# A change to a kernel

A Trainium2 kernel in Tile. Each change is traced through the code before it is run; then its result is given, and at the end why.

## The inputs

From the reference program:

~~~python
kernel_name = 'mk_flamingo_gated_d4_seqx_r8_5b54b5'
~~~

The reference program's inputs, by name, type and shape:

~~~text
x: float32 [32, 128, 128]
ctx_2048: float32 [32, 128, 256]
itok_Bx1_68_817: int32 [32, 1]
mask_BxS2_ik0: int32 [32, 128]
mask_BxS2_if0: int32 [32, 128]
g_xattn: float32 [4]
g_ffn: float32 [4]
L0_xattn_b: float32 [128]
L0_ffn_w1_w: float32 [512, 128]
L0_ffn_w1_s: float32 [512]
L0_ffn_w2_w: float32 [512, 128]
L0_ffn_w2_s: float32 [512]
L0_ffn_h1_w: float32 [512, 512]
L0_ffn_h1_s: float32 [512]
L0_ffn_h2_w: float32 [512, 512]
L0_ffn_h2_s: float32 [512]
L0_ffn_w3_w: float32 [128, 512]
L0_ffn_w3_s: float32 [128]
L1_xattn_w_qkv: float32 [384, 128]
L1_xattn_w_proj: float32 [128, 128]
L1_xattn_b_proj: float32 [128]
L1_ffn_g1: float32 [128]
L1_ffn_g2: float32 [128]
L1_ffn_w_down: float32 [128, 64]
L1_ffn_wq: float32 [64, 64]
L1_ffn_wk: float32 [64, 64]
L1_ffn_wv: float32 [64, 64]
L1_ffn_w_up: float32 [64, 128]
L1_ffn_router_w: float32 [128, 8]
L1_ffn_w1: float32 [8, 128, 256]
L1_ffn_w2: float32 [8, 256, 128]
L1_ffn_w3: float32 [8, 128, 256]
L2_xattn_b: float32 [1]
L2_ffn_gamma: float32 [128]
L2_ffn_beta: float32 [128]
L2_ffn_Wg: float32 [8, 128]
L2_ffn_bg: float32 [8]
L2_ffn_W1: float32 [8, 512, 128]
L2_ffn_b1: float32 [8, 512]
L2_ffn_W2: float32 [8, 128, 512]
L2_ffn_b2: float32 [8, 128]
L3_xattn_W_in: float32 [128, 128]
L3_xattn_b_in: float32 [128]
L3_xattn_g_res: float32 [128]
L3_xattn_g_init: float32 [256]
L3_ffn_w_gate: float32 [512, 128]
L3_ffn_w_up: float32 [512, 128]
L3_ffn_w_down: float32 [128, 512]
~~~

## The kernel

This version passes the check below. Parts that the changes do not touch are left out, as marked.

~~~python
import math
from contextlib import ExitStack
from itertools import chain
import ml_dtypes
import numpy as np
import concourse.bass as bass
import concourse.tile as tile
from concourse import mybir
from concourse._compat import with_exitstack
F32 = mybir.dt.float32
F32R = mybir.dt.float32r
BF = mybir.dt.bfloat16
# ... lines 13 to 18 left out
P = 128
NB = 4
E = 8
SLOTS = 512
CAP = 4096
D = 128
EPS = 1e-5
MORE = (2 * CAP - E) // SLOTS
BLOCKS = E * CAP // SLOTS + MORE + 1
MAGIC = 12582912.0
class _Cols:
    def __init__(self, **widths):
        self.at, self.n = {}, 0
        for name, w in widths.items():
            self.at[name] = (self.n, w)
            self.n += w
    def __call__(self, t, name, parts=slice(None)):
        a, w = self.at[name]
        return t[parts, a : a + w]
CST = _Cols(
# ... lines 39 to 42 left out
COL = _Cols(
    s1=4, s2=4, h1s=4, h2s=4, w3s=1, g1=1, g2=1, gamma=1, beta=1, g_res=1, b=1,
)
ROW = _Cols(g_init=128, b_proj=128, b_in=128, bg=8, gates=8, b=1)
W0 = _Cols(w1=512, w2=512, h1=2048, h2=2048, w3=512)
WA = _Cols(qkv=384, proj=128, down=64, q=64, qs=64, k=64, ks=64, v=64, up=128, router=8)
# ... lines 49 to 72 left out
):
    nc = tc.nc
    B = x.shape[0]
    NG = B // NB
    cp = ctx.enter_context(tc.tile_pool(name="const", bufs=1))
    row = cp.tile([P, ROW.n], F32, name="row")
# ... lines 79 to 83 left out
    col = cp.tile([P, COL.n], F32, name="col")
# ... lines 85 to 87 left out
    dram = ctx.enter_context(tc.tile_pool(name="stacks", bufs=1, space=DRAM))
    xs = []
# ... lines 90 to 100 left out
    wa = cp.tile([P, WA.n], F32, name="wa")
# ... lines 102 to 109 left out
    ones = CST(cst, "ones")
# ... lines 111 to 113 left out
    ones_row = ones[0:1, :]
# ... lines 115 to 119 left out
    n_units_seen, n_avs = [0], [0]
    bias0 = cp.tile([P, B], F32, name="bias0")
# ... lines 122 to 124 left out
    bias2 = cp.tile([P, B], F32, name="bias2")
# ... lines 126 to 134 left out
    with tc.tile_pool(name="prep", bufs=1) as pp, tc.tile_pool(name="prep_ps", bufs=2, space=PSUM) as ppp:
        for name, bias in (("bias0", bias0), ("bias2", bias2)):
# ... lines 137 to 139 left out
            tp = ppp.tile([3 * B, P], BF, tag="tp", name=f"tp_{name}")
# ... lines 141 to 154 left out
        sq = pool.tile([P, NB, D], F32, tag="scr", name="sq")
# ... lines 156 to 159 left out
    def layernorm(pool, a, tag="y", bufs=None, halves=False):
        s = pool.tile([P, NB], F32, tag="st", name="s")
        nc.vector.tensor_reduce(s, a, AX.X, ALU.add)
        nc.vector.tensor_scalar(s, s, -1.0 / D, None, ALU.mult)
        xc = pool.tile([P, NB, D], F32, tag="scr", name="xc")
        nc.vector.tensor_tensor(xc, a, bc(s), ALU.add)
        r = rms_scale(pool, xc)
        y = pool.tile([P, NB, D], F32, tag=tag, name="y", bufs=bufs)
        if halves:
            for e in range(2):
                nc.vector.tensor_tensor(
                    y[:, :, 64 * e : 64 * (e + 1)].rearrange("p b (h d) -> p b h d", d=8),
                    xc.rearrange("p b (h e d) -> p e b h d", e=2, d=8)[:, e],
                    r[:, :, None, None].to_broadcast([P, NB, 8, 8]), ALU.mult,
                )
        else:
            nc.vector.tensor_tensor(y, xc, bc(r), ALU.mult)
        return y
    def transposed(psum, a, n=D, bufs=None):
        tp = psum.tile([P, NB, P], F32, tag="tp", name="tp", bufs=bufs)
        for b in range(NB):
            nc.tensor.transpose(tp[:n, b, :], a[:, b, :], ident)
        return tp[:n]
    def flat(a):
        return a.rearrange("p b s -> p (b s)")
    def add_gated(xg, i, res):
        nc.vector.scalar_tensor_tensor(flat(xg), flat(res), gates[:, i : i + 1], flat(xg), ALU.mult, ALU.add)
    def augmented(pool, src, H, dv, tag, engine):
        va = pool.tile([P, NB, H, dv + 1], F32, tag=tag, name=tag, bufs=3)
        engine(va[:, :, :, 0:dv], src.rearrange("p b (h d) -> p b h d", h=H))
        nc.gpsimd.memset(va[:, :, :, dv : dv + 1], 1.0)
        return va
    def parts_of(pool, src, H, name, query, scale=None):
        n = src.shape[0]
        d = n // H
        hml = pool.tile([P, 3, NB * P], BF, tag="hml", name="hml")[:n]
        whole = pool.tile([P, NB * P], F32, tag="whole", name="whole", bufs=1)[:n]
        rest = pool.tile([P, NB * P], F32, tag="rest", name="rest", bufs=1)[:n]
        if scale is None:
            nc.scalar.copy(whole, src)
        else:
            nc.scalar.mul(whole, src, scale)
        nc.gpsimd.tensor_copy(hml[:, 0], whole)
        nc.vector.tensor_tensor(rest, whole, hml[:, 0], ALU.subtract)
        nc.gpsimd.tensor_copy(hml[:, 1], rest)
        nc.vector.tensor_tensor(hml[:, 2], rest, hml[:, 1], ALU.subtract)
        if query:
            t = dram.tile([d, 3, H, NB * P], BF, name=name)
            for c in range(3):
                nc.sync.dma_start(out=t[:, c].rearrange("d h n -> h d n"), in_=hml[:, c])
        else:
            t = dram.tile([H, d, 3, 3 * NB * P], BF, name=name)
            nc.sync.dma_start(
                out=t.rearrange("h d a n -> (h d) a n"),
# ... lines 214 to 248 stand in the diff
                        out=dst.rearrange("p m b k -> p (m b k)"),
                        in_=src[:, None, :].to_broadcast([3 * self.d, 3, 4 * NB * P]),
                    )
                else:
                    src = parts.rearrange("(h e) d a (c n) -> e (d a c) h n", e=self.halves, n=NB * P)[e]
# ... lines 254 to 260 stand in the diff
                    in_=rows[:, None, :].to_broadcast([3, 4, NB * P]),
# ... lines 262 to 273 stand in the diff
                self.turn(self.AHEAD)
                next(before, None)
# ... lines 276 to 281 stand in the diff
            place = self.place.pop(0)
            ready = bool(self.afters)
            for do in to_finish + place:
                do()
            to_finish.clear()
            if len(self.todo) > ahead:
                self.todo[0][0]()
            if self.last:
                _, products, after = self.last
                products()
                if after:
# ... lines 293 to 316 stand in the diff
            if n_keys == 1:
                return [[(2 * bp, 0), (2 * bp + 1, 0)]]
            return [[(2 * bp + i, 0), (2 * bp + i, 1)] for i in range(2)]
        def product(dst, stat, mov, b, start, whole):
            n = r.halves
            for h in range(4):
                for e in range(n):
                    rows = slice(0, P if whole and e == n - 1 else 96)
# ... lines 325 to 328 left out
        def unit(u):
            state = {}
            def maxima(bp):
                if bp == 0:
                    if u not in loaded:
                        loaded[u] = r.loads(g, q, keys, u)
                    if u + 1 < n_units:
# ... lines 336 to 342 stand in the diff
                    sc = psum.tile([P, 2, 512], F32, tag="sc", name="sc", bufs=2)
                    for i, (b, c) in enumerate(halves):
                        if causal:
                            nc.tensor.matmul(
                                sc[:, i].rearrange("p (h k) -> p h k", h=4), lhsT=ident_b,
                                rhs=CBF(cbf, "causal")[:, None, :].to_broadcast([P, 4, P]),
                                start=True, stop=False, skip_group_check=True,
                            )
                        product(sc[:, i], dq, ks[c], b, not causal, False)
# ... lines 352 to 368 left out
            def placed(negp, dq):
                tp = psum.tile([48, P], BF, tag="tp", name="tpn")
                nc.tensor.transpose(tp, negp.rearrange("p c x -> p (c x)"), ident_b)
                rows = pool.tile([48, P], BF, tag="mrows", name="mrows")
                nc.vector.tensor_copy(rows, tp)
                first = 4 * (r.halves - 1)
                nc.sync.dma_start(
                    out=dq[96:99, first : first + 4].rearrange("p h b q -> p (h b) q"), in_=rows
                )
            def weights(bp):
                dq, ks = loaded[u]
                state[bp] = []
                for halves in tiles_of(bp):
# ... lines 382 to 388 stand in the diff
                        nc.gpsimd.affine_select(
                            out=heads, in_=heads, pattern=[[0, 8], [1, P]], compare_op=ALU.is_ge, fill=0.0,
                            base=0, channel_multiplier=-1,
                        )
                    state[bp].append((halves, w))
# ... lines 394 to 400 stand in the diff
                        for h in range(4):
                            nc.tensor.matmul(
                                av[32 * h : 32 * h + dv + 1, b * P : (b + 1) * P],
                                lhsT=values[c][:, b, 4 * u + h, :], rhs=w[:, i, h, :],
                                start=c == 0, stop=c == n_keys - 1,
                            )
                ot = pool.tile([P, NB, P], F32, tag="ot", name="ot", bufs=1)
                nc.scalar.copy(flat(ot), av)
                to_finish.append(lambda: normalized(ot))
            def normalized(ot):
                tp = psum.tile([P, NB, 4, 32], F32, tag="tp", name="tpo")
# ... lines 412 to 425 left out
    class Routes:
        def __init__(self, keep, name):
            self.name = name
            self.slot = keep.tile([P, NG, 2, NB], I32, name=f"slot_{name}")
            self.weight = keep.tile([P, NG, 2, NB], F32, name=f"weight_{name}")
            self.total = keep.tile([P, E], BF, name=f"total_{name}")
            nc.vector.memset(self.total, 0.0)
            self.room = by_expert.pop()
        def rows(self):
# ... lines 435 to 439 left out
        def take(self, pool, psum, g, logits, rows, gate, eps):
# ... lines 441 to 473 left out
            pos = psum.tile([P, NB, E], F32, tag="tp", name="pos")
# ... lines 475 to 500 left out
            cnt = psum.tile([E, 1], F32, tag="tp", name="cnt")
# ... lines 502 to 507 left out
            pe = psum.tile([1, 2, E], F32, tag="tp", name="pe")
# ... lines 509 to 516 left out
            row = pool.tile([1, 3, n], F32, tag="row", name="row", bufs=1)
# ... lines 518 to 527 left out
        def run(self, pool, psum, weights, cols, turned, hidden, n_f, finish):
# ... lines 529 to 539 left out
            def load(i):
                block, e = static(i) if i < E else dynamic(i - E)
                w = pool.tile([P, cols.n], F32, tag="w", name="w", bufs=3)
                nc.sync.dma_start(out=w, in_=weights[e].rearrange("o p n -> (o p) n"))
                xt = pool.tile([P, SLOTS // P, D], F32, tag="xt", name="xt", bufs=3)
                ins = nc.sync.dma_start(
                    out=xt.rearrange("p c d -> p (c d)"), in_=self.room[block].rearrange("o p n -> (o p) n")
                )
                self.apart(ins, "tiles", "no two tiles share a block")
                return block, w, xt
            def first(i):
                block, w, xt = loaded.pop(i)
                xT = pool.tile([P, SLOTS], F32, tag="xT", name="xT")
                turned(xT, flat(transposed(psum, xt)))
                return block, w, hidden(w, xT)
            def second(block, w, hid):
                y = psum.tile([P, SLOTS], F32, tag="y", name="ye", bufs=1)
                w2 = cols(w, "w2").rearrange("p (f d) -> p f d", d=D)
# ... lines 558 to 566 left out
                self.apart(ins, "tiles", "no two tiles share a block")
# ... lines 568 to 570 left out
            hid, done = first(0), None
            for i in range(n):
                if i + 2 < n:
                    loaded[i + 2] = load(i + 2)
                after = first(i + 1) if i + 1 < n else None
                if done:
                    third(*done)
                done = second(*hid)
                hid = after
            third(*done)
        def fetch(self, pool, g):
            got = pool.tile([P, 2, NB, D], F32, tag="got", name="got")
            for b in range(NB):
                for k in range(2):
                    nc.gpsimd.indirect_dma_start(
                        out=got[:, k, b, :], out_offset=None, in_=self.rows(),
                        in_offset=bass.IndirectOffsetOnAxis(ap=self.slot[:, g, k, b : b + 1], axis=0),
                    )
            return got
        def add(self, g, got):
            for b in range(NB):
                for k in range(2):
                    nc.vector.scalar_tensor_tensor(
# ... lines 594 to 609 stand in the diff
        avs = []
        for i in range(bufs):
# ... lines 612 to 754 stand in the diff
                nc.vector.tensor_tensor(h, y, bc(rms_scale(pool, y)), ALU.mult)
# ... lines 756 to 762 stand in the diff
                yield
                rot = {}
# ... lines 765 to 775 stand in the diff
                        ts.append(t)
                    r = flat(ts[0])
# ... lines 778 to 799 stand in the diff
                    )
                x1 = pool.tile([P, NB, D], F32, tag="x1", name="x1", bufs=1)
                nc.vector.tensor_tensor(x1, po, y, ALU.add)
                add_gated(xs[g], 5, x1)
                yield
# ... lines 805 to 818 stand in the diff
                nc.scalar.mul(xT, tp, COL(col, "g2"))
            def swiglu(w, xT):
                hid = pool.tile([P, 2, SLOTS], F32, tag="hid", name="hid", bufs=3)
                for f in range(2):
                    fs = slice(f * P, (f + 1) * P)
                    p1 = psum.tile([P, SLOTS], F32, tag="h", name="p1", bufs=4)
                    nc.tensor.matmul(p1, lhsT=E1(w, "w1")[:, fs], rhs=xT, start=True, stop=True)
                    p3 = psum.tile([P, SLOTS], F32, tag="h", name="p3", bufs=4)
                    nc.tensor.matmul(p3, lhsT=E1(w, "w3")[:, fs], rhs=xT, start=True, stop=True)
                    sil = pool.tile([P, SLOTS], F32, tag="sil", name="sil", bufs=3)
                    nc.scalar.activation(sil, p1, AF.Silu)
                    nc.vector.tensor_tensor(hid[:, f, :], p3, sil, ALU.mult)
                return hid
            def finish(yT, w, y):
                nc.scalar.copy(yT, y)
            routes1.run(pool, psum, e1_d, E1, turned, swiglu, 2, finish)
# ... lines 835 to 842 stand in the diff
                    gots[0] = routes1.fetch(pool, 0)
                if g + 1 < NG:
                    gots[g + 1] = routes1.fetch(pool, g + 1)
                routes1.add(g, gots.pop(g))
                y = layernorm(pool, xs[g], halves=True)
                yield
# ... lines 849 to 858 stand in the diff
                yield
                yn = layernorm(pool, y, tag="yn", bufs=2)
                add_gated(xs[g], 6, y)
                yield
                fT = pool.tile([P, NB, P], F32, tag="fT", name="fT", bufs=1)
                nc.vector.tensor_scalar(
                    flat(fT), flat(transposed(psum, yn)), COL(col, "gamma"), COL(col, "beta"), ALU.mult, ALU.add
                )
                pl = psum.tile([P, NB, 8], F32, tag="tp", name="pl")
                for b in range(NB):
                    nc.tensor.matmul(pl[:, b, :], lhsT=fT[:, b, :], rhs=wg, start=True, stop=False)
                    nc.tensor.matmul(
                        pl[:, b, :], lhsT=ones_row, rhs=ROW(row, "bg", slice(0, 1)), start=False, stop=True
# ... lines 872 to 878 stand in the diff
                nc.vector.tensor_scalar(xT, tp, COL(col, "gamma"), COL(col, "beta"), ALU.mult, ALU.add)
            def gelu(w, xT):
                hid = pool.tile([P, 4, SLOTS], F32, tag="hid", name="hid", bufs=3)
                for f in range(4):
                    ph = psum.tile([P, SLOTS], F32, tag="h", name="ph", bufs=4)
                    nc.tensor.matmul(
                        ph, lhsT=E2(w, "w1")[:, f * P : (f + 1) * P], rhs=xT, start=True, stop=True
                    )
                    nc.scalar.activation(hid[:, f, :], ph, AF.Gelu, bias=E2(w, "b1")[:, f : f + 1])
# ... lines 888 to 891 left out
    w3 = load_weights(ctx, W3, w3_d, W3.at, "w3")
    with ExitStack() as stack:
        pool = stack.enter_context(tc.tile_pool(name="x3", bufs=2))
        psum = stack.enter_context(tc.tile_pool(name="x3_ps", bufs=2, space=PSUM))
# ... lines 896 to 905 left out
        for g in range(NG):
# ... lines 907 to 913 left out
            for b in range(NB):
                at = g * NB + b
# ... lines 916 to 918 left out
        after = routes2.fetch(pool, 0)
        for g in range(NG):
            bs = slice(g * NB, (g + 1) * NB)
            got = after
            after = routes2.fetch(pool, g + 1) if g + 1 < NG else None
# ... lines 924 to 966 left out
        stack.enter_context(nc.allow_low_precision(reason="small integers, exact in bfloat16"))
        pool, psum = mlp_pools(stack, "f3")
# ... lines 969 to 983 left out
            t = pool.tile([P, 512], F32, tag="wt", name="wt")
# ... lines 985 to 1007 left out
            tp = psum.tile([P, NB, P], BF, tag="tp", name="tpq")
# ... lines 1009 to 1021 left out
                sil = pool.tile([P, 512], F32, tag="sil", name="sil")
# ... lines 1023 to 1034 left out
                tp = psum.tile([P, 4, P], BF, tag="tp", name="tph")
# ... lines 1036 to 1045 left out
            t = pool.tile([P, NB, D], F32, tag="scr", name="t")
# ... lines 1047 to 1063 left out
    parts = dict(
        ident=np.eye(P), cosq=0.5 * cos, sinq=0.5 * sin, cosk=cos, sink=sin,
        iota_s=np.tile(p, (P, 1)), decay=decay, tri=tri, ones=np.ones((P, P)), iota_p=p[:, None],
        rev=np.tile(8 - np.arange(8), (P, 1)), room=np.tile(CAP * np.arange(E) - 1, (P, 1)),
    )
    cst = np.concatenate([np.asarray(parts[n], np.float32) for n in CST.at], axis=1)
    later = np.where(p[None, :] > p[:, None], -1e30, 0.0)
    parts = dict(
        ident=np.eye(P), ones=np.ones((P, P)),
        causal=later, tri=tri,
    )
# ... lines 1075 to 1088 left out
    row = np.concatenate([
        i["L3_xattn_g_init"][:D], i["L1_xattn_b_proj"], i["L3_xattn_b_in"], i["L2_ffn_bg"],
        i["g_xattn"], i["g_ffn"], i["L2_xattn_b"],
    ])
# ... lines 1093 to 1096 left out
        ctx_kT=ctx[:, :, :D].transpose(2, 0, 1),
# ... lines 1098 to 1103 left out
        col=pack(
            COL, s1=column(i["L0_ffn_w1_s"]), s2=column(i["L0_ffn_w2_s"]), h1s=column(i["L0_ffn_h1_s"]),
            h2s=column(i["L0_ffn_h2_s"]), w3s=column(i["L0_ffn_w3_s"]),
             g1=column(i["L1_ffn_g1"]), g2=column(i["L1_ffn_g2"]),
            gamma=column(i["L2_ffn_gamma"]), beta=column(i["L2_ffn_beta"]), g_res=column(i["L3_xattn_g_res"]),
            b=column(i["L0_xattn_b"]),
        ),
        row=row,
        w0=pack(
            W0, w1=i["L0_ffn_w1_w"].T, w2=i["L0_ffn_w2_w"].T, h1=by_chunk(i["L0_ffn_h1_w"].T),
            h2=by_chunk(i["L0_ffn_h2_w"].T), w3=by_chunk(i["L0_ffn_w3_w"].T),
        ),
        wa=pack(
            WA, qkv=i["L1_xattn_w_qkv"].T, proj=i["L1_xattn_w_proj"].T, down=i["L1_ffn_w_down"],
            q=i["L1_ffn_wq"], qs=swapped(i["L1_ffn_wq"]), k=i["L1_ffn_wk"],
            ks=swapped(i["L1_ffn_wk"]), v=i["L1_ffn_wv"], up=i["L1_ffn_w_up"], router=i["L1_ffn_router_w"],
        ),
# ... lines 1121 to 1132 left out
        w3=pack(
            W3, w_in=i["L3_xattn_W_in"].T, gate=i["L3_ffn_w_gate"].T, up=i["L3_ffn_w_up"].T,
            down=by_chunk(i["L3_ffn_w_down"].T),
        ),
        wg=i["L2_ffn_Wg"].T,
    )
def kernel(**inputs):
# ... lines 1140 to 1143 left out
    for name, a in _layout({k: np.asarray(v) for k, v in inputs.items()}).items():
        a = np.ascontiguousarray(a)
        arrays[f"in_{name}_dram"] = a
        args.append(nc.dram_tensor(f"in_{name}_dram", a.shape, mybir.dt.from_np(a.dtype), kind="ExternalInput").ap())
    args.append(nc.dram_tensor("out_0_dram", inputs["x"].shape, F32, kind="ExternalOutput").ap())
# ... lines 1149 to 1152 left out
~~~

## The check

Each version is built for the chip and then run in the instruction-level simulator with its race detector on. The run must end, and the outputs must be finite and agree with the reference within bounds. A version can fail by a data race, a semaphore race, a deadlock, NaN or inf, wrong values, a read of memory that it has not written, or a refusal by the build. The simulator fills memory that was never written with NaN and refuses most reads of bytes that still belong to an earlier tile. Tile gives a tile its slot at its first write; tiles of one tag take their slots in the order in which the code first writes them, while other ready work may be reordered; a deadlock over slots is found when the kernel is built. The race detector takes semaphore waits and drains, with what follows from them, as order. Queue order serves between TensorE's matmuls and transposes, except in the row-tile case below; on another engine it does not order a compute instruction's write after an earlier compute instruction's read, whatever the distance. It also counts as data races, when nothing orders them, two engines on one PSUM bank and 32-partition quadrant, reads included; two matmuls from different row tiles of one tiling mode into one bank and quadrant; and two Pool instructions in which different Q7 cores both read or both write the same 16 partitions, the cores being counted from each operand's start partition. A wait on an engine's compute instruction covers its earlier compute instructions. Most reads of SBUF or PSUM bytes last written under another tensor's name are refused, padding included.

## Change 1, to the kernel above

~~~diff
--- before.py
+++ after.py
@@ -214,35 +214,38 @@
                 in_=hml.rearrange("p c n -> p (c n)")[:, None, :].to_broadcast([n, 3, 3 * NB * P]),
             )
         return t
+    class Slots:
+        def __init__(self, pool, name, n, blocks=4, ones=(96, 99)):
+            self.at, self.tiles, self.readied = 0, [], {}
+            for i in range(n):
+                t = pool.tile([P, blocks, NB, P], BF, name=f"stack_{name}{i}", bufs=1)
+                eng = nc.vector if i % 2 == 0 else nc.gpsimd
+                rows = t.rearrange("p m b k -> p (m b k)")
+                eng.memset(rows, 0.0)
+                if ones:
+                    eng.memset(rows[ones[0] : ones[1]], 1.0)
+                self.tiles.append(t)
+        def ready(self, rows, value):
+            for i in range(len(self.tiles)):
+                self.readied.setdefault(i, []).append((rows, value))
+        def take(self):
+            i = self.at % len(self.tiles)
+            self.at += 1
+            for rows, value in self.readied.pop(i, []):
+                nc.gpsimd.memset(self.tiles[i].rearrange("p m b k -> p (m b k)")[rows], value)
+            return self.tiles[i]
     class Stacks:
-        N = 5
-        def __init__(self, pool, psum, avs, H, d, n_keys, bias=None):
-            self.pool, self.psum, self.avs, self.bias = pool, psum, avs, bias
+        def __init__(self, H, d, queries, keys, bias=None):
+            self.bias, self.slots = bias, [queries] + keys
             self.H, self.halves = H, max(1, d // 8)
             self.d = d // self.halves
-            self.blocks = 4 * self.halves
-            self.slots, self.ahead = {}, {}
-            for n in ["q"] + [f"k{i}" for i in range(n_keys)]:
-                tiles = []
-                for i in range(self.N):
-                    t = pool.tile([P, self.blocks, NB, P], BF, name=f"stack_{n}{i}", bufs=1)
-                    eng = nc.vector if i % 2 == 0 else nc.gpsimd
-                    rows = t.rearrange("p m b k -> p (m b k)")
-                    eng.memset(rows, 0.0)
-                    if n == "q" and bias:
-                        eng.memset(rows[64:96], 1.0)
-                    if n != "q":
-                        eng.memset(rows[96:99], 1.0)
-                    tiles.append(t)
-                self.slots[n] = [0, tiles]
+            self.ahead = {}
         def load(self, n, parts, at, group):
-            slot = self.slots[n]
-            t = slot[1][slot[0] % self.N]
-            slot[0] += 1
+            t = self.slots[n].take()
             heads = slice(0, 9 * self.d)
             for e in range(self.halves):
                 dst = t[heads, 4 * e : 4 * (e + 1)]
-                if n == "q":
+                if n == 0:
                     first = (self.H * e + 4 * at) * NB * P
                     src = parts.rearrange("d c h n -> (d c) (h n)")[:, first : first + 4 * NB * P]
                     nc.sync.dma_start(
@@ -254,7 +257,7 @@
                     nc.sync.dma_start(
                         out=dst.rearrange("p m b k -> p m (b k)"), in_=src[:, 4 * at : 4 * (at + 1)]
                     )
-            if n != "q" and self.bias:
+            if n and self.bias:
                 rows = bias_rows[self.bias][:, group * NB * P : (group + 1) * NB * P]
                 nc.sync.dma_start(
                     out=t[72:75, 0:4].rearrange("p m b k -> p m (b k)"),
@@ -262,12 +265,12 @@
                 )
             return t
         def loads(self, group, q, keys, at):
-            return self.load("q", q, at, group), [self.load(f"k{i}", k, at, group) for i, k in enumerate(keys)]
+            return self.load(0, q, at, group), [self.load(i + 1, k, at, group) for i, k in enumerate(keys)]
     to_place, to_finish = [], []
     class Pipe:
-        AHEAD = 5
+        AHEAD = 4
         def __init__(self):
-            self.todo, self.last, self.afters, self.place = [], None, [], [[], []]
+            self.todo, self.last, self.afters, self.place, self.fill = [], None, [], [[]], []
         def run(self, parts, before, after):
             for weights, products in parts:
                 self.todo.append([weights, products, None])
@@ -276,6 +279,13 @@
             self.todo[-1][2] = after
             for _ in before:
                 pass
+        @staticmethod
+        def advance(queue):
+            if queue:
+                try:
+                    next(queue[0])
+                except StopIteration:
+                    queue.pop(0)
         def turn(self, ahead):
             self.place.append(to_place[:])
             to_place.clear()
@@ -293,24 +303,23 @@
                     self.afters.append(after())
             self.last = self.todo.pop(0) if len(self.todo) > ahead else None
             if ready:
-                try:
-                    next(self.afters[0])
-                except StopIteration:
-                    self.afters.pop(0)
+                self.advance(self.afters)
+            self.advance(self.fill)
         def drain(self):
             while self.todo or self.last:
                 self.turn(0)
             for do in to_finish:
                 do()
             to_finish.clear()
-            for after in self.afters:
-                for _ in after:
-                    pass
-    def attention(r, g, q, keys, values, o, following=None, causal=False):
-        pool, psum = r.pool, r.psum
-        dv = values[0].shape[-1] - 1
+            while self.afters:
+                self.advance(self.afters)
+            while self.fill:
+                self.advance(self.fill)
+    def attention(banks, r, g, q, keys, values, o, following=None, causal=False):
+        pool, psum, avs, n_weights = banks
         n_keys = len(keys)
         n_units = r.H // 4
+        dv = values[0].shape[-1] - 1
         loaded = r.ahead
         r.ahead = {}
         def tiles_of(bp):
@@ -336,7 +345,7 @@
                         loaded[u + 1] = r.loads(g, q, keys, u + 1)
                     state["mx"] = pool.tile([P, 4, NB], F32, tag="mx", name="mx")
                 elif u == n_units - 1 and following is not None:
-                    r.ahead[0] = r.loads(g + 1, *following(), 0)
+                    following()
                 dq, ks = loaded[u]
                 mx = state["mx"]
                 for halves in tiles_of(bp):
@@ -382,7 +391,7 @@
                     sc = psum.tile([P, 2, 512], F32, tag="sc", name="sct", bufs=2)
                     for i, (b, c) in enumerate(halves):
                         product(sc[:, i], ks[c], dq, b, True, True)
-                    w = pool.tile([P, 2, 4, P], F32, tag="w", name="w", bufs=4 * n_keys)
+                    w = pool.tile([P, 2, 4, P], F32, tag="w", name="w", bufs=n_weights)
                     nc.scalar.activation(w.rearrange("p i h k -> p i (h k)"), sc, AF.Exp)
                     if causal:
                         heads = w.rearrange("p i h q -> p (i h) q")
@@ -394,7 +403,7 @@
             def products(bp):
                 if bp == 0:
                     return
-                av = r.avs[n_avs[0] % len(r.avs)]
+                av = avs[n_avs[0] % len(avs)]
                 n_avs[0] += 1
                 for halves, w in state[0] + state[1]:
                     for i, (b, c) in enumerate(halves):
@@ -594,16 +603,24 @@
                         xs[g][:, b, :], got[:, k, b, :], self.weight[:, g, k, b : b + 1], xs[g][:, b, :],
                         ALU.mult, ALU.add,
                     )
-    def attention_layer(before, attend, after):
-        for _ in before(0):
+    class Layer:
+        def __init__(self, stacks, before, given, after, causal=False):
+            self.stacks, self.before, self.given, self.after, self.causal = stacks, before, given, after, causal
+        def begin(self, g):
+            q, keys, _, _ = self.given(g)
+            self.stacks.ahead[0] = self.stacks.loads(g, q, keys, 0)
+    def attend(pipe, banks, jobs):
+        layer, g = jobs[0]
+        for _ in layer.before(g):
             pass
-        pipe = Pipe()
-        for g in range(NG):
-            pipe.run(attend(g), before(g + 1) if g + 1 < NG else iter(()), lambda g=g: after(g))
+        for i, (layer, g) in enumerate(jobs):
+            then, n = jobs[i + 1] if i + 1 < len(jobs) else (None, None)
+            parts = attention(
+                banks, layer.stacks, g, *layer.given(g), (lambda: then.begin(n)) if then else None, layer.causal
+            )
+            pipe.run(parts, then.before(n) if then else iter(()), lambda layer=layer, g=g: layer.after(g))
         pipe.drain()
-    def following(at, g, keys):
-        return (lambda: (at[g + 1][0], keys(g + 1))) if g + 1 < NG else None
-    def attention_pools(stack, name, bufs=2):
+    def attention_pools(stack, name, bufs, n_weights):
         pool = stack.enter_context(tc.tile_pool(name=name, bufs=2))
         stack.enter_context(nc.allow_low_precision(reason="exact parts"))
         psum = stack.enter_context(tc.tile_pool(name=f"{name}_ps", bufs=bufs, space=PSUM))
@@ -612,143 +629,156 @@
             av = psum.tile([P, 512], F32, name=f"av{i}", bufs=1)
             nc.vector.memset(av, 0.0)
             avs.append(av)
-        return pool, psum, avs
+        return pool, psum, avs, n_weights
     def mlp_pools(stack, name):
         pool = stack.enter_context(tc.tile_pool(name=name, bufs=2))
         psum = stack.enter_context(tc.tile_pool(name=f"{name}_ps", bufs=2, space=PSUM))
         return pool, psum
     def values_of(pool, g):
-        v = pool.tile([P, NB, D], F32, tag="v", name="v")
+        v = pool.tile([P, NB, D], F32, tag="v", name="v", bufs=1)
         nc.sync.dma_start(out=v, in_=ctx_all[g * NB : (g + 1) * NB, :, D:].rearrange("b s d -> s b d"))
         return v
     ctx_keys = []
     by_expert = [dram.tile([BLOCKS, P, SLOTS // P * D], F32, name=f"by_expert{i}") for i in range(2)]
+    routes1 = Routes(cp, "r1")
     with ExitStack() as stack:
         w0 = load_weights(stack, W0, w0_d, W0.at, "w0")
-        pool, psum, avs = attention_pools(stack, "a0", 1)
+        banks = attention_pools(stack, "s1", 1, 6)
+        pool = banks[0]
         mlp = stack.enter_context(tc.tile_pool(name="f0", bufs=1))
         psum_h = stack.enter_context(tc.tile_pool(name="f0_ps", bufs=2, space=PSUM))
-        stacks = Stacks(pool, psum, avs, 16, 8, 1, "bias0")
-        at0 = {}
-        h1 = W0(w0, "h1").rearrange("p (c o) -> p c o", c=4)
-        h2 = W0(w0, "h2").rearrange("p (c o) -> p c o", c=4)
-        w3 = W0(w0, "w3").rearrange("p (c o) -> p c o", c=4)
-        zeros = mlp.tile([P, SLOTS // P * D], F32, name="zeros")
-        nc.gpsimd.memset(zeros, 0.0)
-        clear = [(t, n) for t in by_expert for n in range(0, BLOCKS, 4)]
-        def before(g):
-            y = layernorm(pool, xs[g])
-            kT = pool.tile([P, NB * P], F32, tag="kT", name="kT", bufs=1)
-            nc.sync.dma_start(out=kT, in_=ctx_kT[:, g * NB : (g + 1) * NB, :])
-            yield
-            q = parts_of(pool, flat(transposed(psum, y)), 16, f"q0_{g}", True, 8 ** -0.5)
-            k = parts_of(pool, kT, 16, f"k0_{g}", False)
-            ctx_keys.append(k)
-            va = augmented(pool, values_of(pool, g), 16, 8, "va", nc.gpsimd.tensor_copy)
-            o = pool.tile([P, NB, D], F32, tag="o", name="o", bufs=3)
-            at0[g] = q, k, va, o
-        def attend(g):
-            q, k, va, o = at0[g]
-            return attention(stacks, g, q, [k], [va], o, following(at0, g, lambda n: [at0[n][1]]))
-        def cleared():
-            if clear:
-                t, n = clear.pop(0)
-                nc.sync.dma_start(
-                    out=t[n : n + 4].rearrange("n p m -> p n m"),
-                    in_=zeros[:, None, :].to_broadcast([P, 4, SLOTS // P * D]),
-                )
-        def after(g):
-            add_gated(xs[g], 0, at0.pop(g)[-1])
-            y = layernorm(pool, xs[g])
-            yield
-            xT = mlp.tile([P, NB * P], F32, tag="xT", name="xT")
-            nc.vector.tensor_copy(xT, flat(transposed(psum, y)))
-            h = mlp.tile([P, 4, 512], F32, tag="h", name="h", bufs=3)
-            for f in range(4):
-                fs = slice(f * P, (f + 1) * P)
-                p1 = psum_h.tile([P, 512], F32, tag="h", name="p1")
-                nc.tensor.matmul(p1, lhsT=W0(w0, "w1")[:, fs], rhs=xT, start=True, stop=True)
-                p2 = psum_h.tile([P, 512], F32, tag="h", name="p2")
-                nc.tensor.matmul(p2, lhsT=W0(w0, "w2")[:, fs], rhs=xT, start=True, stop=True)
-                sil = mlp.tile([P, 512], F32, tag="sil", name="sil", bufs=2)
-                nc.scalar.activation(sil, p1, AF.Silu, scale=COL(col, "s1")[:, f : f + 1])
-                nc.vector.scalar_tensor_tensor(
-                    h[:, f, :], p2, COL(col, "s2")[:, f : f + 1], sil, ALU.mult, ALU.mult
-                )
-                if f % 2:
-                    cleared()
-                    yield
-            for wt, sc in ((h1, "h1s"), (h2, "h2s")):
-                hn = mlp.tile([P, 4, 512], F32, tag="h", name="hn", bufs=3)
+        class psum:
+            @staticmethod
+            def tile(shape, dtype, tag=None, name=None, bufs=None):
+                return psum_h.tile(shape, dtype, tag="h", name=name)
+        pipe = Pipe()
+        queries = Slots(pool, "q", 4, ones=(64, 96))
+        keys0, keys1 = Slots(pool, "k", 4), Slots(pool, "l", 4)
+        def layer0():
+            stacks = Stacks(16, 8, queries, [keys0], "bias0")
+            at = {}
+            h1 = W0(w0, "h1").rearrange("p (c o) -> p c o", c=4)
+            h2 = W0(w0, "h2").rearrange("p (c o) -> p c o", c=4)
+            w3 = W0(w0, "w3").rearrange("p (c o) -> p c o", c=4)
+            zeros = mlp.tile([P, SLOTS // P * D], F32, name="zeros")
+            nc.gpsimd.memset(zeros, 0.0)
+            clear = [(t, n) for t in by_expert for n in range(0, BLOCKS, 4)]
+            def cleared():
+                if clear:
+                    t, n = clear.pop(0)
+                    nc.sync.dma_start(
+                        out=t[n : n + 4].rearrange("n p m -> p n m"),
+                        in_=zeros[:, None, :].to_broadcast([P, 4, SLOTS // P * D]),
+                    )
+            def before(g):
+                y = layernorm(pool, xs[g], bufs=3)
+                kT = pool.tile([P, NB * P], F32, tag="xT", name="kT", bufs=1)
+                nc.sync.dma_start(out=kT, in_=ctx_kT[:, g * NB : (g + 1) * NB, :])
+                yield
+                q = parts_of(pool, flat(transposed(psum, y)), 16, f"q0_{g}", True, 8 ** -0.5)
+                k = parts_of(pool, kT, 16, f"k0_{g}", False)
+                ctx_keys.append(k)
+                va = augmented(pool, values_of(pool, g), 16, 8, "va", nc.gpsimd.tensor_copy)
+                o = pool.tile([P, NB, D], F32, tag="o", name="o", bufs=3)
+                at[g] = q, [k], [va], o
+            def mlp0(g):
+                y = layernorm(pool, xs[g], bufs=3)
+                yield
+                xT = mlp.tile([P, NB * P], F32, tag="xT", name="xT")
+                nc.vector.tensor_copy(xT, flat(transposed(psum, y)))
+                h = mlp.tile([P, 4, 512], F32, tag="h", name="h", bufs=2)
                 for f in range(4):
-                    ph = psum_h.tile([P, 512], F32, tag="h", name="ph")
-                    for c in range(4):
-                        nc.tensor.matmul(
-                            ph, lhsT=wt[:, c, f * P : (f + 1) * P], rhs=h[:, c, :], start=c == 0, stop=c == 3
-                        )
-                    nc.scalar.activation(hn[:, f, :], ph, AF.Gelu, scale=COL(col, sc)[:, f : f + 1])
+                    fs = slice(f * P, (f + 1) * P)
+                    p1 = psum_h.tile([P, 512], F32, tag="h", name="p1")
+                    nc.tensor.matmul(p1, lhsT=W0(w0, "w1")[:, fs], rhs=xT, start=True, stop=True)
+                    p2 = psum_h.tile([P, 512], F32, tag="h", name="p2")
+                    nc.tensor.matmul(p2, lhsT=W0(w0, "w2")[:, fs], rhs=xT, start=True, stop=True)
+                    sil = mlp.tile([P, 512], F32, tag="sil", name="sil", bufs=2)
+                    nc.scalar.activation(sil, p1, AF.Silu, scale=COL(col, "s1")[:, f : f + 1])
+                    nc.vector.scalar_tensor_tensor(
+                        h[:, f, :], p2, COL(col, "s2")[:, f : f + 1], sil, ALU.mult, ALU.mult
+                    )
                     if f % 2:
                         cleared()
                         yield
-                h = hn
-            po = psum_h.tile([P, NB * P], F32, tag="h", name="po")
-            for c in range(4):
-                nc.tensor.matmul(po, lhsT=w3[:, c, :], rhs=h[:, c, :], start=c == 0, stop=c == 3)
-            t = mlp.tile([P, NB, P], F32, tag="t", name="t")
-            nc.scalar.mul(flat(t), po, COL(col, "w3s"))
-            add_gated(xs[g], 4, transposed(psum, t))
-        attention_layer(before, attend, after)
-        while clear:
-            cleared()
-    with ExitStack() as stack:
-        pool, psum, avs = attention_pools(stack, "a1")
-        stacks = Stacks(pool, psum, avs, 16, 8, 2)
-        qkv = WA(wa, "qkv")
-        at1 = {}
-        def before(g):
-            y = layernorm(pool, xs[g], bufs=1)
-            yield
-            xT = pool.tile([P, NB, P], F32, tag="xT", name="xT", bufs=1)
-            nc.scalar.copy(xT, transposed(psum, y))
-            yield
-            pq = psum.tile([P, NB, P], F32, tag="tp", name="pq")
-            nc.tensor.matmul(flat(pq), lhsT=qkv[:, 0:128], rhs=flat(xT), start=True, stop=True)
-            q = parts_of(pool, flat(pq), 16, f"q1_{g}", True, 8 ** -0.5)
-            pk = psum.tile([P, NB, P], F32, tag="tp", name="pk")
-            nc.tensor.matmul(flat(pk), lhsT=qkv[:, 128:256], rhs=flat(xT), start=True, stop=True)
-            k = parts_of(pool, flat(pk), 16, f"k1_{g}", False)
-            yield
-            pv = psum.tile([P, NB, D], F32, tag="tp", name="pv")
-            for b in range(NB):
-                nc.tensor.matmul(pv[:, b, :], lhsT=xT[:, b, :], rhs=qkv[:, 256:384], start=True, stop=True)
-            va = augmented(pool, pv, 16, 8, "va", nc.scalar.copy)
-            vc = augmented(pool, values_of(pool, g), 16, 8, "vc", nc.gpsimd.tensor_copy)
-            o = pool.tile([P, NB, D], F32, tag="o", name="o", bufs=3)
-            at1[g] = q, k, va, vc, o
-        def attend(g):
-            q, k, va, vc, o = at1[g]
-            return attention(stacks, g, q, [ctx_keys[g], k], [vc, va], o, following(at1, g, lambda n: [ctx_keys[n], at1[n][1]]))
-        def after(g):
-            o = at1.pop(g)[-1]
-            oT = pool.tile([P, NB, P], F32, tag="oT", name="oT", bufs=1)
-            nc.scalar.copy(oT, transposed(psum, o))
-            yield
-            po = psum.tile([P, NB, D], F32, tag="tp", name="po")
-            for b in range(NB):
-                nc.tensor.matmul(po[:, b, :], lhsT=oT[:, b, :], rhs=WA(wa, "proj"), start=True, stop=False)
-                nc.tensor.matmul(
-                    po[:, b, :], lhsT=ones_row, rhs=ROW(row, "b_proj", slice(0, 1)), start=False, stop=True
-                )
-            add_gated(xs[g], 1, po)
-            yield
-        attention_layer(before, attend, after)
-    routes1 = Routes(cp, "r1")
-    with ExitStack() as outer:
-        with ExitStack() as stack:
-            pool, psum, avs = attention_pools(stack, "a1f")
-            stacks = Stacks(pool, psum, avs, 16, 4, 1)
-            at1f = {}
+                for wt, sc in ((h1, "h1s"), (h2, "h2s")):
+                    hn = mlp.tile([P, 4, 512], F32, tag="h", name="hn", bufs=2)
+                    for f in range(4):
+                        ph = psum_h.tile([P, 512], F32, tag="h", name="ph")
+                        for c in range(4):
+                            nc.tensor.matmul(
+                                ph, lhsT=wt[:, c, f * P : (f + 1) * P], rhs=h[:, c, :], start=c == 0, stop=c == 3
+                            )
+                        nc.scalar.activation(hn[:, f, :], ph, AF.Gelu, scale=COL(col, sc)[:, f : f + 1])
+                        cleared()
+                        yield
+                    h = hn
+                po = psum_h.tile([P, NB * P], F32, tag="h", name="po")
+                for c in range(4):
+                    nc.tensor.matmul(po, lhsT=w3[:, c, :], rhs=h[:, c, :], start=c == 0, stop=c == 3)
+                t = pool.tile([P, NB, P], F32, tag="scr", name="t")
+                nc.scalar.mul(flat(t), po, COL(col, "w3s"))
+                add_gated(xs[g], 4, transposed(psum, t))
+                done.add(g)
+            def after(g):
+                add_gated(xs[g], 0, at.pop(g)[-1])
+                pipe.fill.append(mlp0(g))
+                yield
+            return Layer(stacks, before, lambda g: at[g], after)
+        done = set()
+        def layer1():
+            stacks = Stacks(16, 8, queries, [keys0, keys1])
+            qkv = WA(wa, "qkv")
+            at = {}
             def before(g):
+                if g == 0:
+                    queries.ready(slice(64, 96), 0.0)
+                while g not in done:
+                    pipe.advance(pipe.fill)
+                y = layernorm(pool, xs[g], bufs=3)
+                yield
+                xT = pool.tile([P, NB, P], F32, tag="xT", name="xT", bufs=1)
+                nc.scalar.copy(xT, transposed(psum, y))
+                yield
+                pq = psum.tile([P, NB, P], F32, name="pq")
+                nc.tensor.matmul(flat(pq), lhsT=qkv[:, 0:128], rhs=flat(xT), start=True, stop=True)
+                q = parts_of(pool, flat(pq), 16, f"q1_{g}", True, 8 ** -0.5)
+                yield
+                pk = psum.tile([P, NB, P], F32, name="pk")
+                nc.tensor.matmul(flat(pk), lhsT=qkv[:, 128:256], rhs=flat(xT), start=True, stop=True)
+                k = parts_of(pool, flat(pk), 16, f"k1_{g}", False)
+                yield
+                pv = psum.tile([P, NB, D], F32, name="pv")
+                for b in range(NB):
+                    nc.tensor.matmul(pv[:, b, :], lhsT=xT[:, b, :], rhs=qkv[:, 256:384], start=True, stop=True)
+                va = augmented(pool, pv, 16, 8, "va", nc.scalar.copy)
+                vc = augmented(pool, values_of(pool, g), 16, 8, "vc", nc.gpsimd.tensor_copy)
+                o = pool.tile([P, NB, D], F32, tag="o", name="o", bufs=3)
+                at[g] = q, [ctx_keys[g], k], [vc, va], o
+            def after(g):
+                o = at.pop(g)[-1]
+                oT = pool.tile([P, NB, P], F32, tag="oT", name="oT", bufs=1)
+                nc.scalar.copy(oT, transposed(psum, o))
+                yield
+                po = psum.tile([P, NB, D], F32, name="po")
+                for b in range(NB):
+                    nc.tensor.matmul(po[:, b, :], lhsT=oT[:, b, :], rhs=WA(wa, "proj"), start=True, stop=False)
+                    nc.tensor.matmul(
+                        po[:, b, :], lhsT=ones_row, rhs=ROW(row, "b_proj", slice(0, 1)), start=False, stop=True
+                    )
+                add_gated(xs[g], 1, po)
+                done.add(8 + g)
+                yield
+            return Layer(stacks, before, lambda g: at[g], after)
+        def layer1f():
+            stacks = Stacks(16, 4, queries, [keys1])
+            at = {}
+            def before(g):
+                if g == 0:
+                    keys1.ready(slice(32, 64), 0.0)
+                    keys1.ready(slice(64, 96), 0.0)
+                while 8 + g not in done:
+                    pipe.advance(pipe.afters)
                 y = layernorm(pool, xs[g], bufs=3)
                 yield
                 h = pool.tile([P, NB, D], F32, tag="scr", name="h")
@@ -756,7 +786,7 @@
                 yield
                 hT = pool.tile([P, NB, P], F32, tag="scr", name="hT")
                 nc.scalar.mul(hT, transposed(psum, h), COL(col, "g1"))
-                pc = psum.tile([P, NB, P], F32, tag="tp", name="pc")
+                pc = psum.tile([P, NB, P], F32, name="pc")
                 nc.tensor.matmul(flat(pc)[0:64], lhsT=WA(wa, "down"), rhs=flat(hT), start=True, stop=True)
                 cT = pool.tile([64, NB, P], F32, tag="cT", name="cT", bufs=1)
                 nc.scalar.copy(cT, pc[0:64])
@@ -765,11 +795,11 @@
                 for n in "qk":
                     ts = []
                     for wn, tab in ((n, "cos"), (n + "s", "sin")):
-                        pr = psum.tile([P, NB, P], F32, tag="tp", name="pr")[0:64]
+                        pr = psum.tile([P, NB, P], F32, name="pr")[0:64]
                         nc.tensor.matmul(
                             flat(pr), lhsT=WA(wa, wn, slice(0, 64)), rhs=flat(cT), start=True, stop=True
                         )
-                        t = pool.tile([64, NB, P], F32, tag="rt", name="rt")
+                        t = pool.tile([P, NB, P], F32, tag="scr", name="rt")[0:64]
                         nc.vector.tensor_tensor(
                             t, pr, CST(cst, tab + n)[0:64, None, :].to_broadcast([64, NB, P]), ALU.mult
                         )
@@ -778,22 +808,19 @@
                     nc.gpsimd.tensor_tensor(r, flat(ts[0]), flat(ts[1]), ALU.add)
                     rot[n] = parts_of(pool, r, 16, f"{n}1f_{g}", n == "q")
                     yield
-                pv = psum.tile([P, NB, P], F32, tag="tp", name="pv")
+                pv = psum.tile([P, NB, P], F32, name="pv")
                 for b in range(NB):
                     nc.tensor.matmul(
                         pv[:, b, 0:64], lhsT=cT[:, b, :], rhs=WA(wa, "v", slice(0, 64)), start=True, stop=True
                     )
                 va = augmented(pool, pv[:, :, 0:64], 16, 4, "va", nc.scalar.copy)
                 o = pool.tile([P, NB, 64], F32, tag="o", name="o", bufs=3)
-                at1f[g] = rot["q"], rot["k"], va, o, y
-            def attend(g):
-                q, k, va, o, _ = at1f[g]
-                return attention(stacks, g, q, [k], [va], o, following(at1f, g, lambda n: [at1f[n][1]]), causal=True)
+                at[g] = rot["q"], [rot["k"]], [va], o, y
             def after(g):
-                _, _, _, o, y = at1f.pop(g)
+                _, _, _, o, y = at.pop(g)
                 oT = pool.tile([64, NB, P], F32, tag="oT", name="oT", bufs=1)
                 nc.scalar.copy(oT, transposed(psum, o, 64))
-                po = psum.tile([P, NB, D], F32, tag="tp", name="po")
+                po = psum.tile([P, NB, D], F32, name="po")
                 for b in range(NB):
                     nc.tensor.matmul(
                         po[:, b, :], lhsT=oT[:, b, :], rhs=WA(wa, "up", slice(0, 64)), start=True, stop=True
@@ -805,14 +832,17 @@
                 t = pool.tile([P, NB, D], F32, tag="ta", name="t")
                 nc.vector.tensor_tensor(t, x1, bc(rms_scale(pool, x1)), ALU.mult)
                 yield
-                tT = pool.tile([P, NB, P], F32, tag="tT", name="tT", bufs=1)
+                tT = pool.tile([P, NB, P], F32, tag="scr", name="tT")
                 nc.scalar.mul(tT, transposed(psum, t), COL(col, "g2"))
-                pl = psum.tile([P, NB, 8], F32, tag="tp", name="pl")
+                pl = psum.tile([P, NB, 8], F32, name="pl")
                 for b in range(NB):
                     nc.tensor.matmul(pl[:, b, :], lhsT=tT[:, b, :], rhs=WA(wa, "router"), start=True, stop=True)
                 routes1.take(pool, psum, g, pl, t, 5, 0.0)
                 yield
-            attention_layer(before, attend, after)
+            return Layer(stacks, before, lambda g: at[g][:4], after, causal=True)
+        layers = layer0(), layer1(), layer1f()
+        attend(pipe, banks, [(layer, g) for layer in layers for g in range(NG)])
+    with ExitStack() as outer:
         with ExitStack() as stack:
             pool, psum = mlp_pools(stack, "f1")
             def turned(xT, tp):
@@ -835,8 +865,12 @@
     routes2 = Routes(cp, "r2")
     with ExitStack() as outer:
         with ExitStack() as stack:
-            pool, psum, avs = attention_pools(stack, "a2")
-            stacks = Stacks(pool, psum, avs, 8, 16, 1, "bias2")
+            banks = attention_pools(stack, "a2", 2, 4)
+            pool, psum, _, _ = banks
+            pipe = Pipe()
+            stacks = Stacks(
+                8, 16, Slots(pool, "q2", 4, 8, (64, 96)), [Slots(pool, "k2", 4, 8)], "bias2"
+            )
             at2, gots = {}, {}
             def before(g):
                 if g == 0:
@@ -849,10 +883,7 @@
                 q = parts_of(pool, flat(transposed(psum, y)), 16, f"q2_{g}", True, 0.25)
                 va = augmented(pool, values_of(pool, g), 8, 16, "va", nc.gpsimd.tensor_copy)
                 o = pool.tile([P, NB, D], F32, tag="o", name="o", bufs=3)
-                at2[g] = q, va, o
-            def attend(g):
-                q, va, o = at2[g]
-                return attention(stacks, g, q, [ctx_keys[g]], [va], o, following(at2, g, lambda n: [ctx_keys[n]]))
+                at2[g] = q, [ctx_keys[g]], [va], o
             def after(g):
                 add_gated(xs[g], 2, at2.pop(g)[-1])
                 y = layernorm(pool, xs[g], tag="y2", bufs=1)
@@ -872,7 +903,7 @@
                     )
                 routes2.take(pool, psum, g, pl, yn, 6, 1e-8)
                 yield
-            attention_layer(before, attend, after)
+            attend(pipe, banks, [(Layer(stacks, before, lambda g: at2[g], after), g) for g in range(NG)])
         with ExitStack() as stack:
             pool, psum = mlp_pools(stack, "f2")
             def turned(xT, tp):
~~~

### Trace

1. Hunks in order.
 - `Slots` replaces the tiles inside `Stacks`: 4 per name instead of 5, with lazy clears from `ready` applied in `take`.
 - `load`/`loads` index slots by number, 0 being queries.
 - `Pipe`: `AHEAD` 5 to 4, `place` seeded with one empty list instead of two, plus a `fill` queue and `advance`.
 - `attention` takes `banks`; `following()` calls `then.begin(n)`; tag `w` has `n_weights` slots.
 - `Layer`/`attend` replace `attention_layer`; jobs of three layers form one pipe.
 - `values_of` has `bufs=1`; `routes1` is created earlier.
 - Layers 0, 1 and 1f share pool `s1`, the slot sets `queries`, `keys0`, `keys1`, and `psum_h` tag `h`; `kT`, `rt`, `tT` and `t` change tags.
 - Layer 2 gets its own 4-slot sets of 8 blocks, with `n_weights` 4.

2. PSUM banks of `s1`. `sc` is [P, 2, 512] F32, 2 banks, times 2 slots: 4. `tp` with one slot: 1. `av`: `range(bufs)` with 1: 1. `psum_h` tag `h`: 2. The total is 8, which fits. Layer 2 has `sc` 4, `tp` 2, `av` 2: also 8.

3. Does a 4-slot stack hold a unit long enough? With one part per bp, part p of a unit is 2u+bp, and its weights run in turn p+4, since `len(self.todo) > ahead`. Unit u is loaded in `maxima` of part 2(u-1). The slot's earlier user u-4 has its last weights in turn 2(u-4)+1+4 = 2u-3, written before part 2u-2. Closed. Placement is delayed by one turn, still ahead of weights four turns later.

4. Weights tiles in layer 1: `tiles_of` gives 2 tiles per bp, so one unit has 4. The next unit's bp 0 adds 2 before `products` of the earlier unit is written. That makes 6, equal to `banks = attention_pools(stack, "s1", 1, 6)`. Layer 2 has 2+1 = 3 of 4. No slot cycle here.

5. Tag `scr` has 2 slots. In 1f `h` lives over one yield. The other 1f generator may write `sq` in that gap, which takes the second slot; `tT` is read at once by the router matmuls. `mlp0` uses two (`xc`, `sq`), but layer 1's `before(g)` insists on `g` being in `done`, so no `mlp0` remains when a 1f `h` is live. The two `rt` tiles are consumed in one step. Tag `y` has 3 slots: g-1, g and g+1 are live at once in 1f, which fits.

6. The waits in generators: `while g not in done: pipe.advance(pipe.fill)` needs `mlp0(g)` queued. Layer 0's `after(g)` appended it about a layer earlier. `while 8 + g not in done` likewise finds layer 1's `after(g)`. Layer 1's `before` ends in 5 `next` calls, and `begin` is reached in the eighth part after 7. At most 7 are also needed by 1f: its printed yields after `y`, `h`, the `cT` step and each of `q`, `k` give 6.

7. Which rows must hold what?
 - Layers 0 and 1 have d=8, so `heads = slice(0, 9 * self.d)` is rows 0:72.
 - 1f has `Stacks(16, 4, ...)`: `halves = max(1, 0) = 1`, d=4, so rows 0:36 are loaded.
 - `product` always contracts `slice(0, P if whole and e == n - 1 else 96)`, at least rows 0:96.
 - Rows 36:72 of a query slot keep layer 1's queries during 1f, as nothing clears them. Hence the `keys1` slot must have zeros in rows 36:72 for the product to be right. That is the purpose of `keys1.ready(slice(32, 64), 0.0)` and `keys1.ready(slice(64, 96), 0.0)`. The partition starts 32 and 64 each cover 32 rows, and the loads rewrite 32:36 afterwards.

8. When do those clears happen? `ready` sets an entry for all four indices, and `take` does `self.readied.pop(i, [])`, so each is used once, at that slot's next take. The question is whether the next take belongs to 1f. `before(0)` of 1f is the `before` of the job (layer1, NG-1), and `ready` sits in its first step. `run` does, per part, `self.turn(self.AHEAD)` then `next(before, None)`. So `ready` runs after part 0 of that job.

9. Takes of `keys1` by hand. Each group has `n_units` = 16/4 = 4 takes and there are 4 slots, so unit u always gets slot u.
 - Job (layer1, NG-1): unit 0 was loaded by `begin`; part 0 loads unit 1 (slot 1). Then `ready` marks slots 0..3.
 - Part 2 is `maxima(0)` of unit 1 and loads unit 2: `take` pops slot 2, clears rows 32:96, then the DMA writes layer 1 keys into rows 0:72.
 - Part 4 does the same for unit 3, slot 3.
 - Part 7, `begin(0)` of 1f: slot 0 is cleared and loaded in 0:36, correct. Slot 1 follows, correct.
 - 1f unit 2 takes slot 2: `readied` has no entry left, so only rows 0:36 are written. Rows 36:72 still hold layer 1's keys of group NG-1. Slot 3 is the same.

10. Could the omitted loop in `attention` move the takes before `ready`? `begin` reads `at[g]`, which exists only after 6 `next` calls, and it runs in the last part's `maxima`. The first `next` must therefore come at the latest after part 1, while unit 2's load is in part 2. The order in step 9 stands.

11. Effect: for units 2 and 3 of every 1f group, scores gain the sum over rows 36:72 of stale layer 1 queries times stale layer 1 keys. Later takes never clear these slots. All bytes are finite and written under the same tile name, so neither NaN nor a stale-tile refusal follows. Both the `sc` for maxima and the transposed one carry the same term, so the softmax stays finite but is a different distribution for half of the heads.

12. The same pattern with `queries.ready(slice(64, 96), 0.0)`: it is set after part 0 of (layer0, NG-1). Layer 0's units 2 and 3 of that last group then take query slots 2 and 3 with rows 72:96 zeroed, so the bias rows 72:75 of the keys meet zeros and `bias0` is dropped there. For layer 1 itself, rows 72:96 stay zero because loads touch only 0:72, so the stale bias in `keys0` does no harm. How large `bias0` is stands in lines left out.

13. Ordering of the new memsets: each is a Pool write on a named tile ahead of the DMA into it. Tile tracks write-after-read against earlier matmuls and write-after-write against the DMA, so there is no race. The SBUF total cannot be formed from the printed lines.

14. Weighing: slots, banks and waits of the pipe close in the printed lines. The certain fault on every schedule is the one-shot clear spent by layer 1's last two units (steps 8 to 11), with the lost bias of step 12 beside it. Both yield finite numbers. The forecast is that the run ends and the comparison with the reference fails.

Verdict before the run: it gives wrong values (chance of passing: 6 in 100).

### Result

The version produced NaN or inf.

~~~text
NonfiniteError: by_expert1_141 has 4224 nan elements, 6.4453125%
~~~

## Trying a fix

The message names `by_expert1_141`: 4224 NaN elements, 6.4453125%, so 65536 elements were checked, one [P, 512] block, and 4224 is 33 rows of 128. The change moves `routes1 = Routes(cp, "r1")` ahead of `layer0()`. `Routes.__init__` executes `self.room = by_expert.pop()`, so when `clear` is built from `by_expert`, only `by_expert0` remains. `by_expert1` gets no zeros; rows that no token is scattered to stay NaN, and `load` reads whole blocks. The repair must list both tensors before the pop; copying the list keeps the constant pool's allocation early. Apart from this, steps 8, 9, 11 and 12 show the one-shot slot clears spent on the earlier layer's last group. `begin` comes after that group's last take and before the new layer's first, so the clears move there.

~~~diff
--- before.py
+++ after.py
@@ -607,5 +607,9 @@
         def __init__(self, stacks, before, given, after, causal=False):
             self.stacks, self.before, self.given, self.after, self.causal = stacks, before, given, after, causal
+        clears = ()
         def begin(self, g):
+            if g == 0:
+                for slots, rows in self.clears:
+                    slots.ready(rows, 0.0)
             q, keys, _, _ = self.given(g)
             self.stacks.ahead[0] = self.stacks.loads(g, q, keys, 0)
@@ -641,4 +645,5 @@
     ctx_keys = []
     by_expert = [dram.tile([BLOCKS, P, SLOTS // P * D], F32, name=f"by_expert{i}") for i in range(2)]
+    to_clear = list(by_expert)
     routes1 = Routes(cp, "r1")
     with ExitStack() as stack:
@@ -663,5 +668,5 @@
             zeros = mlp.tile([P, SLOTS // P * D], F32, name="zeros")
             nc.gpsimd.memset(zeros, 0.0)
-            clear = [(t, n) for t in by_expert for n in range(0, BLOCKS, 4)]
+            clear = [(t, n) for t in to_clear for n in range(0, BLOCKS, 4)]
             def cleared():
                 if clear:
@@ -732,6 +737,4 @@
             at = {}
             def before(g):
-                if g == 0:
-                    queries.ready(slice(64, 96), 0.0)
                 while g not in done:
                     pipe.advance(pipe.fill)
@@ -770,12 +773,11 @@
                 done.add(8 + g)
                 yield
-            return Layer(stacks, before, lambda g: at[g], after)
+            layer = Layer(stacks, before, lambda g: at[g], after)
+            layer.clears = [(queries, slice(64, 96))]
+            return layer
         def layer1f():
             stacks = Stacks(16, 4, queries, [keys1])
             at = {}
             def before(g):
-                if g == 0:
-                    keys1.ready(slice(32, 64), 0.0)
-                    keys1.ready(slice(64, 96), 0.0)
                 while 8 + g not in done:
                     pipe.advance(pipe.afters)
@@ -840,5 +842,7 @@
                 routes1.take(pool, psum, g, pl, t, 5, 0.0)
                 yield
-            return Layer(stacks, before, lambda g: at[g][:4], after, causal=True)
+            layer = Layer(stacks, before, lambda g: at[g][:4], after, causal=True)
+            layer.clears = [(keys1, slice(32, 64)), (keys1, slice(64, 96))]
+            return layer
         layers = layer0(), layer1(), layer1f()
         attend(pipe, banks, [(layer, g) for layer in layers for g in range(NG)])
~~~

`clear` again holds 40 entries, 20 per tensor. Each `mlp0` calls `cleared` ten times, so four groups empty it; NG is likely 8. Every 1f slot now gets its zeros at its first take in that layer, and layer 0's last group keeps its bias rows. No tile is added, so space is unchanged. The remaining risk is a value fault in the merged layers that the NaN hid, or a race around the later memsets. Chance of passing: 84 in 100.

The patched version passed the check.

The run confirms that the combined patch passes; it was not run on a chip. It cures the missing zeros and gives up nothing of the merge. Moving the one-shot clears was never run without the list repair, so only the code supports that half. "NG is likely 8" follows from printed lines: `NB = 4`, `B = x.shape[0]`, `NG = B // NB`, and x is [32, 128, 128]. The patch does not restore the removed `while clear: cleared()`: the 40 entries are all issued only if NG is at least 4, so a smaller NG would need that loop again.

## Why change 1 failed

The rule is code order: a reader that needs every element of a list that `pop` shortens must read it before the pop, or from a copy made before the pop, or add the popped element from where it is kept. The need for zeros comes from the check's NaN fill and from `load`, which reads every slot of a block, filled or not. Before the change, layer 0 built `clear` before `Routes` was called, and `while clear: cleared()` issued whatever was left.

On a chip the empty slots would hold leftover bytes. Whether these reach tokens in other slots depends on how the transpose treats them, which the printed code does not settle.

The trace in hindsight. Step 1 noted "`routes1` is created earlier", and no later step visited it. It was assumed that moving a constructor changes nothing. Reading `Routes.__init__` and the comprehension inside `layer0()` in execution order would have shown the loss. Step 1 also left out the removed `while clear: cleared()`, whose count had to be redone.

Step 5 counts only `xc` and `sq` for `mlp0`, but its `t` now has tag `scr` too. It is written and read within one step of the generator, so the result does not turn on it.

Step 14's "Both yield finite numbers" covered only the faults it had found, so its forecast that the run ends with a failed comparison was wrong.

Steps 8, 9, 11 and 12 describe a second fault that follows from the code. The patched version mends it by marking the slots in `begin`, but no run separated it from the NaN, so its effect on the values was not measured.

To carry over. When a change moves a constructor that mutates a shared list, such as one that pops from it, replay every reader of that list in the new order. Then check that each DRAM block read whole has all its bytes cleared or written beforehand.
